# A change to a kernel

A Trainium2 kernel in raw Bass. Each change is traced through the code before it is run; then its result is given, and at the end why.

## The inputs

From the reference program:

~~~python
kernel_name = 'mk_decoder_postln_d2_seqx_r8_3a38f2'
~~~

The reference program's inputs, by name, type and shape:

~~~text
x: float32 [16, 64, 512]
ctx_4096: float32 [16, 64, 512]
mask_1x1xSxS2_ff0: float32 [1, 1, 64, 64]
L0_attn_wq: float32 [4096, 512]
L0_attn_wk: float32 [1024, 512]
L0_attn_wv: float32 [1024, 512]
L0_attn_wo: float32 [512, 4096]
L0_xattn_Wq: float32 [512, 64]
L0_xattn_Wkv: float32 [1024, 64]
L0_xattn_Wout: float32 [64, 512]
L0_xattn_b_out: float32 [64]
L0_xattn_g: float32 [1, 64, 1]
L0_ffn_gate_q: int32 [1792, 512]
L0_ffn_gate_s: float32 [1792, 4]
L0_ffn_up_q: int32 [1792, 512]
L0_ffn_up_s: float32 [1792, 4]
L0_ffn_down_q: int32 [512, 1792]
L0_ffn_down_s: float32 [512, 14]
L1_attn_w_qkv: float32 [512, 6144]
L1_attn_w_o: float32 [4096, 512]
L1_xattn_q_proj_w: float32 [4096, 512]
L1_xattn_k_proj_w: float32 [1024, 512]
L1_xattn_v_proj_w: float32 [1024, 512]
L1_xattn_o_proj_w: float32 [512, 4096]
L1_xattn_q_norm_w: float32 [128]
L1_xattn_k_norm_w: float32 [128]
L1_ffn_W_base: float32 [512, 512]
L1_ffn_b_base: float32 [512]
L1_ffn_W_gate: float32 [8, 512]
L1_ffn_W_thr: float32 [512]
L1_ffn_b_thr: float32 [1]
L1_ffn_A_w: float32 [8, 16, 512]
L1_ffn_B_w: float32 [8, 512, 16]
~~~

## The kernel

This version passes the check below. Parts that the changes do not touch are left out, as marked.

~~~python
from contextlib import ExitStack
import concourse.bass as bass
from concourse import mybir
F32 = mybir.dt.float32
F32R = mybir.dt.float32r
I32 = mybir.dt.int32
ALU = mybir.AluOpType
ACT = mybir.ActivationFunctionType
AX_X = mybir.AxisListType.X
P = 128
B, S, DM = 16, 64, 512
TOK = B * S
NT = TOK // P
KT = DM // P
NKV, G, HD = 8, 4, 128
HALF = TOK // 2
EPS = 1e-5
# ... lines 18 to 31 left out
def units(rms):
    q = [("q", g, n) for n in range(2) for g in range(G)]
    if rms:
        return [("kv", 0, n) for n in range(4)] + q
    return [("k", 0, 0), ("k", 0, 1)] + q + [("v", 0, 0), ("v", 0, 1)]
def events(text):
    out = []
    for word in text.split():
        age = word.count("-")
        word = word.rstrip("-")
        out.append((word[:2], int(word[2:]), age))
# ... lines 43 to 55 stand in the diff
    return [e for e in ev if attend or not e[2]]
def later(events, kinds, by):
    out, held = [], []
    for e in events:
# ... lines 60 to 68 left out
def program(nc, a):
    with ExitStack() as ctx:
# ... lines 71 to 74 left out
        X = keep("X", [P, NT * DM])
# ... lines 76 to 85 left out
        onecol = keep("onecol", [P, 16])
        banks = ctx.enter_context(nc.psum_tensor("banks", [P, 8 * 512], F32))
        pb = [banks[:, i * 512:(i + 1) * 512] for i in range(8)]
# ... lines 89 to 91 left out
        with ExitStack() as sa:
            def sb(name, shape, dt=F32):
                return sa.enter_context(nc.sbuf_tensor(name, shape, dt))
# ... lines 95 to 98 left out
            kst = sb("kst", [P, NT, HD])
            sq = sb("sq", [P, 8, 2 * S])
# ... lines 101 to 103 left out
            vh = sb("vh", [P, NT, HD], F32R)
            vl = sb("vl", [P, NT, HD], F32R)
# ... lines 106 to 109 left out
            vst = sb("vst", [P, NT, HD])
# ... lines 111 to 115 left out
            junk = sb("junk", [P, HD])
            kss = sb("kss", [P, NT])
            kms = sb("kms", [P, NT])
            rk = sb("rk", [P, NT])
            qms = sb("qms", [P, 4, 8])
# ... lines 121 to 126 stand in the diff
            x_wraw = sb("x_wraw", [P, 2, XW])
            x_wh = sb("x_wh", [P, 2, XW], F32R)
            x_wl = sb("x_wl", [P, 2, XW], F32R)
# ... lines 130 to 165 left out
            def sb(name, shape, dt=F32):
                return sf.enter_context(nc.sbuf_tensor(name, shape, dt))
# ... lines 168 to 177 left out
        with ExitStack() as sg:
            def sb(name, shape, dt=F32):
                return sg.enter_context(nc.sbuf_tensor(name, shape, dt))
# ... lines 181 to 196 left out
            g_ws = sb("g_ws", [P, 2, NT])
            g_wr = sb("g_wr", [P, NT])
# ... lines 199 to 205 stand in the diff
            (w_hi, w_lo), (x_hi, x_lo) = w, x
            nc.tensor.matmul(out, w_hi, x_hi, start=start, stop=False)
            nc.tensor.matmul(out, w_hi, x_lo, start=False, stop=False)
            return nc.tensor.matmul(out, w_lo, x_hi, start=False, stop=stop)
        def xtile(t):
            return X[:, t * DM:(t + 1) * DM] if isinstance(t, int) else X[:, bass.ds(t * DM, DM)]
        const_in = sem("const_in")
# ... lines 213 to 227 left out
        LN_NORMS = {"attn0": 0, "xattn0": 1, "ffn0": 2, "attn1": 3, "xattn1": 4, "ffn1": 5}
# ... lines 229 to 236 left out
            w_hi=48, w_ready=48,
            vt_done=16, v_hi=16, v_ready=16,
# ... lines 239 to 245 stand in the diff
        ld_b = sem("ld_b")
        xs = {n: sem("x_" + n) for n in (
            "w0", "w1", "w2", "wneg", "wsp", "wos", "woc", "u", "u_out", "bm", "bc", "zero", "cin", "ctin0", "ctin1", "xhi", "xsp", "chi",
            "csp", "k", "kneg", "kexp", "kt", "ekt", "g", "gt", "m", "krz", "mr", "q", "qmax", "qsub", "qexp",
            "qsum", "qrec", "qn", "qt", "qcp", "out", "oc", "osq", "var", "sd", "rd", "y", "r", "xcp")}
        fs = {n: sem("f_" + n) for n in (
# ... lines 252 to 258 stand in the diff
        def dve_norm_stats(dve, name, t, src):
            n = 8 * LN_NORMS[name]
# ... lines 261 to 264 left out
            nc.vector.tensor_scalar(var_eps[:, t:t + 1], mv[:, t, 1:2], EPS, None, ALU.add).then_inc(ln_stat, 1)
# ... lines 266 to 270 left out
        def dve_normalise(dve, name, t, src, dst):
            dve.wait_ge(ln_rstd, 8 * LN_NORMS[name] + t + 1)
            nc.vector.tensor_scalar(dst, src, mv[:, t, 0:1], rstd[:, t:t + 1],
                                    ALU.subtract, ALU.mult).then_inc(ln_done, 1)
# ... lines 275 to 292 left out
        class Stage:
            def __init__(self, name, index, rms, before, w_in, w_out, bias_in, per_head_bias, scale):
                self.name, self.index, self.rms, self.before = name, index, rms, before
                self.w_in, self.w_out, self.bias_in = w_in, w_out, bias_in
                self.per_head_bias, self.scale = per_head_bias, scale
                self.units = units(rms)
                self.k_c, self.v_c, self.q_c = (0, 1, 2) if rms else (0, 5, 1)
            def unit_read(self, i, u):
                if u < 0:
                    i, u = i - 1, u + 12
                if self.rms:
# ... lines 304 to 308 left out
            def last_unit_of(self, c):
                if self.rms and c < 2:
# ... lines 311 to 314 left out
            def need(self, eng, name, n):
                if isinstance(n, int) and n <= 0:
                    return
                eng.wait_ge(*self.at(name, n))
        stages = [
            Stage("attn0", 0, False, None, a["a0_in"], a["a0_out"], a["causal"], False, HD ** -0.5),
            Stage("attn1", 1, False, "ffn0", a["a1_in"], a["a1_out"], a["alibi"], True, HD ** -0.5),
# ... lines 322 to 325 left out
        def spread_rows(col):
            return col.rearrange("p (c o) -> p c o", o=1).to_broadcast([P, 8, S])
# ... lines 328 to 336 left out
        def sp_attention(sp, st):
# ... lines 338 to 354 left out
            if st.before:
                sp.wait_ge(*stage_end(st.before))
            if st.name == "attn0":
# ... lines 358 to 363 left out
                sp.dma_start(ident[:, :], a["ident"]).then_inc(const_in, 16)
            if not st.per_head_bias:
                sp.dma_start(bias[:, 0, :], st.bias_in).then_inc(ld_b, 16)
# ... lines 367 to 372 stand in the diff
                sp.dma_start(X[:, :].rearrange("p (t d) -> p t d", t=NT), a["x"]).then_inc(x_in, 16)
            load_bias(0)
            st.need(sp, "w_ready", 5)
            load_w(0, 5, 4)
            def step(i, more):
                if more:
# ... lines 379 to 384 left out
                for c in range(4):
                    if more:
# ... lines 387 to 390 left out
                if more:
# ... lines 392 to 395 left out
            with sp.Fori(1, NKV - 1) as i:
                step(i, True)
            step(NKV - 1, False)
        def pe_attention(pe, st):
            def unit(i, u):
# ... lines 401 to 414 left out
                else:
                    for m in range(2):
                        t = 2 * n + m
                        for k in range(KT):
                            last = mm3(bank[:, 2 * m * HD:2 * (m + 1) * HD],
# ... lines 420 to 422 left out
            def scores(i, pair):
                wait(pe, *st.unit_read(i, (7 if st.rms else 5) + 4 * (pair // 2)))
                if st.rms:
                    st.need(pe, "kt_ready", 2 * i + 2)
                st.need(pe, "s_out", 4 * i + pair)
                for c in range(2):
                    for m in range(4):
                        col = pair * 2 * P + m * S
                        last = nc.tensor.matmul(pb[2][:, (4 * c + m) * S:(4 * c + m + 1) * S],
                                                q_sb[:, 4 * (pair % 2) + m, c * P:(c + 1) * P], k_sb[:, col:col + S],
# ... lines 433 to 446 stand in the diff
                    st.need(pe, "ss_out", 4 * i)
                else:
# ... lines 449 to 452 left out
            def transpose_v(i, n):
                if st.name == "attn0" and isinstance(i, int) and i == 0 and n == 0:
                    pe.wait_ge(const_in, 16)
# ... lines 456 to 481 left out
            def project_out(i, t, tail):
                st.need(pe, "o_ready", 8 * i + 2 * (t // 2) + 2)
                st.need(pe, "x_added", 8 * i + t - 1 if tail and t else 8 * i + t)
                if tail and t == 1:
                    st.need(pe, *(("ss_out", 32) if st.rms else ("v_ready", 16)))
# ... lines 487 to 494 left out
            def run(i, events, tail=False):
                for kind, n, age in events:
                    j = i - age
                    if kind == "U_":
# ... lines 499 to 505 stand in the diff
                    elif kind == "VT":
                        transpose_v(j, n)
# ... lines 508 to 512 left out
                        project_out(j, n, tail and age == 1)
            if st.name != "attn0":
                pe.wait_ge(const_set, 2)
# ... lines 516 to 521 stand in the diff
                run(i, schedule(st.rms, True, True))
            run(NKV - 1, schedule(st.rms, "last", True))
            for kind, t, age in schedule(st.rms, False, True):
                run(NKV, [(kind, t, age)], True)
# ... lines 526 to 529 left out
                if kind == "WO" and t >= 2 and st.name != "attn0":
                    pe_transpose_tile(pe, st.name, t - 2, pb[t % 2], st.unit_read(NKV, -1))
# ... lines 532 to 535 left out
            if st.name != "attn0":
                pe_transpose_tile(pe, st.name, NT - 2, pb[0], st.unit_read(NKV, -1))
# ... lines 538 to 540 left out
            if st.name != "attn0":
                pe_transpose_tile(pe, st.name, NT - 1, pb[1], st.unit_read(NKV, -1))
        def act_attention(act, st):
            def unit(i, u):
# ... lines 545 to 550 left out
                        nc.scalar.activation(junk[:, :], kst[:, 2 * n + m, :], ACT.Square,
                                             accum_out=kss[:, 2 * n + m:2 * n + m + 1]).then_inc(A["k_ss"], 1)
                    return
# ... lines 554 to 560 stand in the diff
                    nc.scalar.activation(q_sb[:, :, g * S:(g + 1) * S], bank[:, :].rearrange("p (c s) -> p c s", c=8),
                                         ACT.Copy).then_inc(A["q_free" if st.rms else "proj_free"], 1)
                else:
# ... lines 564 to 566 left out
            def k_scale(i, n):
                st.need(act, "kt_done", 2 * i + n + 1)
                st.need(act, "kf_ready", 1)
# ... lines 570 to 578 left out
            def run(i, events):
                for kind, n, age in events:
# ... lines 581 to 598 left out
                    elif kind == "WS":
                        if n == 0:
                            st.need(act, "wo_done", 8 * j)
                        act.wait_ge(ld_o[n], 16 * (NKV * st.index + j + 1))
                        nc.scalar.activation(woh[:, n, :], raw[:, n, :], ACT.Copy).then_inc(A["wo_hi"], 1)
            if st.before:
                act.wait_ge(*stage_end(st.before))
            run(0, later(schedule(st.rms, True, False), ("SC",), 2))
            run(1, later(schedule(st.rms, True, True), ("SC",), 2))
            with act.Fori(2, NKV - 1) as i:
                run(i, later(schedule(st.rms, True, True), ("SC",), 2))
            run(NKV - 1, later(schedule(st.rms, "last", True), ("SC",), 2))
            for kind, t, age in schedule(st.rms, False, True):
                run(NKV, [(kind, t, age)])
# ... lines 613 to 628 left out
        def dve_attention(dve, st):
# ... lines 630 to 638 left out
            def k_mean_square(i, n):
                st.need(dve, "k_ss", 8 * i + 2 * n + 2)
                nc.vector.tensor_scalar(kms[:, 2 * n:2 * n + 2], kss[:, 2 * n:2 * n + 2], 1.0 / HD, EPS,
                                        ALU.mult, ALU.add).then_inc(A["k_ms"], 1)
            def k_normalise(i, n):
                st.need(dve, "k_rs", 4 * i + n + 1)
                for m in range(2):
                    t = 2 * n + m
                    last = nc.vector.tensor_scalar(kst[:, t, :], kst[:, t, :], rk[:, t:t + 1], None, ALU.mult)
                last.then_inc(A["k_nrm"], 1)
            def v_low(i, n):
# ... lines 650 to 662 stand in the diff
                st.need(dve, "sc_done", 4 * i + pair + 1)
                st.need(dve, "t_done", 4 * (i - 1) + pair + 1)
                if st.per_head_bias:
# ... lines 666 to 668 left out
                if st.rms:
                    st.need(dve, "q_rs", 4 * i + 2 * (pair // 2) + 2)
                    nc.vector.tensor_tensor(rows, pb[2][:, :].rearrange("p (c s) -> p c s", c=8),
                                            spread_rows(rq[:, pair, :]), ALU.mult).then_inc(A["s_out"], 1)
                    st.need(dve, "s_out", 4 * i + pair + 1)
                    nc.vector.tensor_tensor(by_row(sc_sb, pair), by_row(sc_sb, pair), b, ALU.add).then_inc(A["s_msk"], 1)
                    st.need(dve, "s_msk", 4 * i + pair + 1)
                else:
                    for c in range(2):
                        last = nc.vector.scalar_tensor_tensor(
                            sc_sb[:, pair, 4 * c:4 * c + 4, :],
                            pb[2][:, c * 4 * S:(c + 1) * 4 * S].rearrange("p (t s) -> p t s", t=4), st.scale, b[:, c],
                            ALU.mult, ALU.add)
                    last.then_inc(A["s_out"], 1)
                    st.need(dve, "s_out", 4 * i + pair + 1)
                nc.vector.tensor_reduce(smax[:, pair, :], rows, AX_X, ALU.max).then_inc(A["s_max"], 1)
                st.need(dve, "s_max", 4 * i + pair + 1)
                nc.vector.tensor_tensor(rows, rows, spread_rows(smax[:, pair, :]), ALU.subtract).then_inc(A["s_sub"], 1)
            def sums(i, pair):
                st.need(dve, "exp_done", 4 * i + pair + 1)
                nc.vector.tensor_reduce(ssum[:, pair, :], sc_sb[:, pair, :, :], AX_X, ALU.add).then_inc(A["s_sum"], 1)
                st.need(dve, "s_sum", 4 * i + pair + 1)
                nc.vector.reciprocal(rs[:, pair, :], ssum[:, pair, :]).then_inc(A["s_rec"], 1)
            def run(i, events):
                for kind, n, age in events:
                    j = i - age
                    if kind == "U_":
                        unit(j, n)
                        if st.rms and 1 <= n < 5:
                            k_mean_square(j, n - 1)
                        if st.rms and 2 <= n < 6:
                            k_normalise(j, n - 2)
# ... lines 701 to 706 stand in the diff
                    elif kind == "SU":
                        sums(j, n)
# ... lines 709 to 719 left out
                    elif kind == "WO":
                        st.need(dve, "wo_done", 8 * j + n + 1)
                        bank = wo_bank(n, isinstance(i, int) and i == NKV and age == 1)
                        nc.vector.tensor_tensor(xtile(n), bank[:, :], xtile(n), ALU.add).then_inc(A["x_added"], 1)
# ... lines 724 to 727 left out
            def order(project, attend):
                both = []
                for e in schedule(st.rms, project, attend):
# ... lines 731 to 734 left out
            if st.before:
                dve.wait_ge(*stage_end(st.before))
# ... lines 737 to 743 stand in the diff
            run(0, order(True, False))
            if not st.before:
                dve.wait_ge(x_in, 16)
            run(1, order(True, True))
            with dve.Fori(2, NKV - 1) as i:
                run(i, order(True, True))
            run(NKV - 1, order("last", True))
            for kind, t, age in order(False, True):
                run(NKV, [(kind, t, age)])
# ... lines 753 to 756 left out
                if kind == "WO":
                    st.need(dve, "x_added", 56 + t + 1)
                    dve_norm_stats(dve, st.name, t, xtile(t))
                    if t >= 1:
                        dve_normalise(dve, st.name, t - 1, xtile(t - 1), xtile(t - 1))
# ... lines 762 to 765 left out
            dve_normalise(dve, st.name, NT - 1, xtile(NT - 1), xtile(NT - 1))
# ... lines 767 to 775 left out
        def pool_attention(pool, st):
            def split_chunk(i, c):
                slot = c if c < 5 else 4
                pool.wait_ge(ld_w[c], 16 * (NKV * st.index + i + 1))
                st.need(pool, "proj_done", 12 * (i - 1) + st.last_unit_of(c) + 1)
                src = raw[:, slot, :]
                hi, lo = (w[:, c].rearrange("p k n -> p (k n)") for w in (wh, wl))
                carry_waits(pool, pool_passed)
                nc.gpsimd.tensor_scalar(hi, src, 1.0, 0.0, ALU.mult, ALU.add).then_inc(A["w_hi"], 1)
                st.need(pool, "w_hi", 6 * i + c + 1)
                nc.gpsimd.tensor_tensor(lo, src, f32(hi), ALU.subtract).then_inc(A["w_ready"], 1)
            def split_v(i, n):
                st.need(pool, "kv_free", 4 * i + 2 * n + 2)
                st.need(pool, "pv_done", 4 * (i - 1) + 2 * n + 2)
                hi, lo, src = vh[:, 4 * n:4 * n + 4, :], vl[:, 4 * n:4 * n + 4, :], vst[:, 4 * n:4 * n + 4, :]
                carry_waits(pool, pool_passed)
                nc.gpsimd.tensor_scalar(hi, src, 1.0, 0.0, ALU.mult, ALU.add).then_inc(A["v_hi"], 1)
                st.need(pool, "v_hi", 2 * i + n + 1)
                nc.gpsimd.tensor_tensor(lo, src, f32(hi), ALU.subtract).then_inc(A["v_ready"], 1)
            def normalise(i, pair):
                st.need(pool, "s_rec", 4 * i + pair + 1)
                rows = sc_sb[:, pair, :, :]
                nc.gpsimd.tensor_tensor(rows, rows, spread_rows(rs[:, pair, :]), ALU.mult).then_inc(A["p_ready"], 1)
            def k_root(i, n):
                st.need(pool, "k_ms", 4 * i + n + 1)
                nc.gpsimd.tensor_tensor(rk[:, 2 * n:2 * n + 2], kms[:, 2 * n:2 * n + 2], mhalf[:, 0:2],
                                        ALU.pow).then_inc(A["k_rs"], 1)
            def q_root(i, j):
                n, c = j // 2, j % 2
                st.need(pool, "ss_out", 4 * i + j + 1)
                nc.gpsimd.tensor_tensor(rq[:, 2 * n:2 * n + 2, 4 * c:4 * c + 4], qms[:, 2 * n:2 * n + 2, 4 * c:4 * c + 4],
                                        mhalf[:, 0:8].rearrange("p (a m) -> p a m", a=2), ALU.pow).then_inc(A["q_rs"], 1)
# ... lines 808 to 837 stand in the diff
                        normalise(i - 1, 2)
                        normalise(i - 1, 3)
                    if more:
                        split_chunk(i + 1, 0)
                    normalise(i, 0)
                    if more:
                        split_chunk(i + 1, 1)
                    normalise(i, 1)
                    if more:
                        for c in range(2, 6):
                            split_chunk(i + 1, c)
            if st.before:
                pool.wait_ge(*stage_end(st.before))
            for c in range(2):
                split_chunk(0, c)
            if not st.before:
                pool.wait_ge(x0_ready, 4)
            for c in range(2, 6):
                split_chunk(0, c)
            step(0, False, True)
# ... lines 858 to 863 stand in the diff
                pool_split_ffn1(pool, 0)
                pool_split_ffn1(pool, 1)
# ... lines 866 to 907 left out
        X_PE = x_order("QT0' K3' KT2' M1'' Q3' KT3' QT1' OUT1'' KT4' XT''' QT2' KT5' Q0 QT3' KT6' VAR'' K0 KT7' "
                     "QT4' Q1 G0' Q2 QT5' M0' KT0 K1 QT6' G1' QT7' KT1 K2 OUT0' ")
        X_DVE = x_order("qs0' kn0' qm1' kz'' qs1' y''' m0'' kn1' sm0' bn''' qm2' kn2' xn''' qs2' sm1' kn3' m1'' "
                     "qm3' qs3' sm2' sm3' xl''' qm0 ")
        X_ACT = x_order("gt1'' qe1' kc1' qc7'' ke4' ke5' qe2' qc0' kc2' ke6' ke7' ch xhi kc3' qe3' qc1' kc4' "
                     "xh''' qc2' kc5' sq'' qc3' kc6' ln'' qc4' oc'' kc7' rd'' gt0' ke0 ke1 qc5' qe0 qc6' ke2 "
                     "kc0 ke3 ")
        X_POOL = x_order("xl2 cl en4' en5' en6' en7' r'' en0 rs'' en1 en2 cp'' en3 ")
        def x_run(eng, order, event, after=None):
# ... lines 917 to 1038 left out
        def act_xattn_setup(act, part):
# ... lines 1040 to 1054 left out
            nc.scalar.activation(x_xh[:, :], xtile(0), ACT.Copy).then_inc(xs["xhi"], 1)
        def act_xattn(act):
            act.wait_ge(xs["bc"], 1)
            def event(kind, u, q):
# ... lines 1059 to 1063 left out
                elif kind == "xhi" and not (isinstance(q, int) and q == 0):
                    wait(act, xs["q"], 8 * q)
                    nc.scalar.activation(x_xh[:, :], xtile(q), ACT.Copy).then_inc(xs["xhi"], 1)
# ... lines 1067 to 1118 left out
        def dve_xattn_setup(dve, part):
            if part == 0:
                dve.wait_ge(xs["w1"], 32)
                nc.vector.tensor_reduce(x_wos[:, :], x_wo[:, :, :], AX_X, ALU.add).then_inc(xs["wos"], 1)
                nc.vector.memset(x_eps[:, :], EPS)
                dve.wait_ge(xs["wos"], 1)
                nc.vector.scalar_tensor_tensor(
                    x_woc[:, :, :], x_wos[:, :].rearrange("p (k o) -> p k o", o=1).to_broadcast([P, 4, S]), -1.0 / S,
                    x_wo[:, :, :], ALU.mult, ALU.add).then_inc(xs["woc"], 1)
# ... lines 1128 to 1130 left out
        def dve_xattn(dve):
            def event(kind, u, q):
                pair = slice(2 * (u % 2), 2 * (u % 2) + 2)
                heads = x_e[:, pair, :].rearrange("p b (h d) -> p (b h) d", h=XH)
                if kind == "kn":
                    wait(dve, xs["k"], 8 * q + 2 * u + 2)
                    wait(dve, xs["kexp"], 8 * (q - 1) + 2 * u + 2)
                    nc.vector.tensor_reduce(x_knm[:, 2 * u:2 * u + 2], x_k2, AX_X, ALU.min).then_inc(xs["kneg"], 1)
                elif kind == "qm":
                    wait(dve, xs["q"], 8 * q + 2 * u + 2)
                    nc.vector.tensor_reduce(x_qmx[:, u % 2, :], x_q2, AX_X, ALU.max).then_inc(xs["qmax"], 1)
# ... lines 1142 to 1147 left out
                elif kind == "sm":
                    wait(dve, xs["qexp"], 4 * q + u + 1)
                    nc.vector.tensor_reduce(x_qs[:, u % 2, :], heads, AX_X, ALU.add).then_inc(xs["qsum"], 1)
# ... lines 1151 to 1170 left out
                elif kind == "y":
# ... lines 1172 to 1174 left out
                    nc.vector.scalar_tensor_tensor(x_y[:, :], x_oc[:, :], x_bg[:, 1:2], x_rd[:, :], ALU.mult,
                                                   ALU.mult).then_inc(xs["y"], 1)
                elif kind == "bn":
# ... lines 1178 to 1183 left out
                    nc.vector.tensor_scalar(var_eps[:, 0:1], mv[:, 0, 1:2], EPS, None, ALU.add).then_inc(ln_stat, 1)
                elif kind == "xn":
# ... lines 1186 to 1188 left out
                    nc.vector.tensor_scalar(x_xn[:, :], x_r[:, :], mv[:, 0, 0:1], rstd[:, 0:1],
                                            ALU.subtract, ALU.mult).then_inc(ln_done, 1)
# ... lines 1191 to 1209 left out
        def input_low(pool, q):
            wait(pool, xs["xhi"], q + 1)
            nc.gpsimd.tensor_tensor(x_xl[:, :], xtile(q), f32(x_xh[:, :]), ALU.subtract).then_inc(xs["xsp"], 1)
        def pool_xattn(pool):
            pool.wait_ge(*stage_end("attn0"))
            nc.gpsimd.memset(x_m[:, :, :, :], 0.0).then_inc(xs["zero"], 1)
            def event(kind, u, q):
# ... lines 1217 to 1221 left out
                elif kind == "en":
                    wait(pool, xs["qrec"], 4 * q + s + 1)
                    wait(pool, xs["qt"], 8 * q + u - 3)
                    nc.gpsimd.tensor_tensor(
# ... lines 1226 to 1228 left out
                        ALU.mult).then_inc(xs["qn"], 1)
                elif kind == "r":
                    wait(pool, xs["y"], q + 1)
                    wait(pool, ln_done, 8 + q)
                    nc.gpsimd.tensor_tensor(x_r[:, :], x_y[:, :], xtile(q), ALU.add).then_inc(xs["r"], 1)
# ... lines 1234 to 1236 left out
                elif kind == "cp":
                    wait(pool, ln_done, 8 + q + 1)
                    carry_waits(pool, pool_passed)
                    nc.gpsimd.tensor_copy(xtile(q), x_xn[:, :]).then_inc(xs["xcp"], 1)
# ... lines 1241 to 1245 left out
        def sp_ffn0(sp):
            def load(i):
                for c in range(3):
                    wait(sp, fs["dq"], 3 * (i - 1) + c + 1)
                    q, s = a["f_q"], a["f_s"]
                    if isinstance(i, int):
                        q, s = q[i, c], s[i:i + 1, c].to_broadcast([P, 1024])
                    else:
                        q = q[bass.ds(i, 1), c].rearrange("o p n -> p (o n)")
                        s = s[bass.ds(i, 1), c].to_broadcast([P, 1024])
# ... lines 1256 to 1269 left out
        def pe_ffn0(pe, first_half):
# ... lines 1271 to 1282 left out
            def down(i, tiles):
                for t in tiles:
                    wait(pe, fs["w"], 3 * i + 3)
                    wait(pe, fs["i"], 4 * i + (2 if t < 4 else 4))
                    wait(pe, fs["add"], 8 * i + t - 1)
# ... lines 1288 to 1316 left out
        def act_ffn0(act):
# ... lines 1318 to 1327 left out
            def step(i, before, more):
# ... lines 1329 to 1331 left out
                if before:
# ... lines 1333 to 1335 left out
                if more:
# ... lines 1337 to 1340 left out
                if more:
# ... lines 1342 to 1348 left out
        def dequantise(dve, i, c):
            wait(dve, fs[f"in{c}"], 32 * (i + 1))
            wait(dve, fs["w"], 3 * (i - 1) + c + 1)
            nc.vector.tensor_tensor(f_w[:, c, :], f_q[:, c, :], f_s[:, c, :], ALU.mult).then_inc(fs["dq"], 1)
        def dve_ffn0(dve):
            def hidden(i, u):
                wait(dve, fs["sg"], 4 * i + u + 1)
                wait(dve, fs["i"], 4 * i + u - 1)
                nc.vector.tensor_tensor(f_it[:, u % 2, :], pb[2 + u % 2][:, :], f_sg[:, u % 2, :],
                                        ALU.mult).then_inc(fs["it"], 1)
            def add(i, t):
                wait(dve, fs["dn"], 8 * i + t + 1)
                wait(dve, fs["add"], 8 * (i - 1) + t + 1 if t < 4 else 8 * i + 4)
                nc.vector.tensor_tensor(xtile(t), pb[4 + t % 2][:, :], xtile(t), ALU.add).then_inc(fs["add"], 1)
            def step(i, before, more):
                hidden(i, 0)
                hidden(i, 1)
                if before:
                    for t in range(4, NT):
                        add(i - 1, t)
                hidden(i, 2)
                if more:
                    dequantise(dve, i + 1, 0)
                hidden(i, 3)
                if not more:
                    return
                for t in range(4):
                    add(i, t)
# ... lines 1377 to 1384 left out
            for t in range(NT):
                add(NF - 1, t)
                wait(dve, fs["add"], 8 * (NF - 1) + t + 1)
                dve_norm_stats(dve, "ffn0", t, xtile(t))
                if t >= 1:
                    dve_normalise(dve, "ffn0", t - 1, xtile(t - 1), xtile(t - 1))
                if t >= 5:
                    dve_transpose_tile(dve, "ffn0", t - 5, pb[(t - 5) % 2])
            dve_normalise(dve, "ffn0", NT - 1, xtile(NT - 1), xtile(NT - 1))
# ... lines 1394 to 1399 left out
        def pool_ffn0(pool):
# ... lines 1401 to 1406 left out
            def split_context(h):
                pool.wait_ge(fs["cin"], 16 * (h + 1))
                for m in range(2):
                    k = 2 * h + m
                    carry_waits(pool, pool_passed)
                    nc.gpsimd.tensor_scalar(cTh[:, k, :], f_c[:, m, :], 1.0, 0.0, ALU.mult,
                                            ALU.add).then_inc(fs["chi"], 1)
# ... lines 1414 to 1416 left out
            def step(i, before, more):
                low_hidden(i, 0)
                low_hidden(i, 1)
                if before:
                    low_weight(pool, i, 2)
                low_hidden(i, 2)
                if more:
                    low_weight(pool, i + 1, 0)
                low_hidden(i, 3)
                if more:
# ... lines 1427 to 1445 left out
        def sp_ffn1(sp):
# ... lines 1447 to 1451 left out
            sp.wait_ge(A["wo_ready"], 96)
            sp.dma_start(g_bb[:, :], a["g_bbase"].to_broadcast([P, DM])).then_inc(gs["in3"], 16)
# ... lines 1454 to 1462 stand in the diff
            nc.gpsimd.tensor_scalar(g_h[:, cols], g_raw[:, cols], 1.0, 0.0, ALU.mult, ALU.add).then_inc(gs["hi"], 1)
            pool.wait_ge(gs["hi"], n + 1)
            nc.gpsimd.tensor_tensor(g_l[:, cols], g_raw[:, cols], f32(g_h[:, cols]),
                                    ALU.subtract).then_inc(gs["w"], 1)
        def pool_ffn1(pool):
            pool.wait_ge(gs["in3"], 32)
            for t in range(NT):
                pool.wait_ge(xt_done, 24 + t + 1)
                nc.gpsimd.tensor_tensor(xtile(t), xtile(t), g_bb[:, :], ALU.add).then_inc(gs["xb"], 1)
            for t in range(NT):
                pool_norm_root(pool, "ffn1", t)
        def dve_ffn1(dve):
# ... lines 1475 to 1479 left out
            def spread(per_tile, n):
                return per_tile.rearrange("p (t o) -> p t o", o=1).to_broadcast([P, NT, n])
            def route():
                link(nc.vector.tensor_reduce(g_mx[:, :], g_lg[:, :, 0:E_], AX_X, ALU.max))
                dve.wait_ge(gs["in3"], 32)
                nc.vector.tensor_scalar(g_e[:, :, E_:E_ + 2], g_lg[:, :, E_:E_ + 2], g_bt[:, 0:1], -1.0,
                                        ALU.add, ALU.mult)
# ... lines 1487 to 1489 left out
                nc.vector.tensor_scalar(g_sum[:, 1, :], g_e[:, :, E_], 1.0, None, ALU.add)
                link(nc.vector.tensor_reduce(g_sum[:, 0, :], g_e[:, :, 0:E_], AX_X, ALU.add))
                link(nc.vector.reciprocal(g_rec[:, :, :], g_sum[:, :, :]))
                link(nc.vector.tensor_tensor(g_ad[:, :, :], g_e[:, :, 0:E_], spread(g_rec[:, 0, :], E_), ALU.mult))
                link(nc.vector.scalar_tensor_tensor(g_w[:, :, :], spread(g_rec[:, 1, :], E_), -0.125,
                                                    g_ad[:, :, :], ALU.mult, ALU.add))
                link(nc.vector.tensor_scalar(g_w[:, :, :], g_w[:, :, :], 0.0, None, ALU.max))
                link(nc.vector.tensor_reduce(g_ws[:, 0, :], g_w[:, :, :], AX_X, ALU.add))
                link(nc.vector.tensor_scalar(g_ws[:, 1, :], g_ws[:, 0, :], 0.0, None, ALU.is_equal))
                link(nc.vector.tensor_tensor(g_ws[:, 0, :], g_ws[:, 0, :], g_ws[:, 1, :], ALU.add))
                link(nc.vector.reciprocal(g_wr[:, :], g_ws[:, 0, :]))
                link(nc.vector.tensor_tensor(g_wn[:, :, :], g_w[:, :, :], spread(g_wr[:, :], E_), ALU.mult))
            def weigh(n):
                rows = slice(4 * n, 4 * n + 4)
                dve.wait_ge(gs["hd"], 4 * n + 4)
                nc.vector.scalar_tensor_tensor(
                    g_z[:, rows, :].rearrange("p t (e r) -> p (t e) r", e=E_),
                    g_hid[:, rows, :].rearrange("p t (e r) -> p (t e) r", e=E_), 2.0,
                    g_wn[:, rows, :].rearrange("p t (e o) -> p (t e) o", o=1).to_broadcast([P, 4 * E_, R_]),
                    ALU.mult, ALU.mult).then_inc(gs["z"], 1)
# ... lines 1510 to 1513 left out
            def finish(t):
                dve.wait_ge(gs["p2"], t + 1)
                dve.wait_ge(gs["xb"], t + 1)
# ... lines 1517 to 1525 stand in the diff
            route()
            weigh(0)
# ... lines 1528 to 1536 left out
        def dve_logits(dve, t):
            dve.wait_ge(gs["p1"], t + 1)
            nc.vector.tensor_copy(g_lg[:, t, :], GATE[t % 2][:, E_ * R_:GC]
                                  ).then_inc(gs["ev"], 1)
        def act_hidden(act, t):
            act.wait_ge(gs["ev"], t + 1)
# ... lines 1543 to 1564 left out
            def transpose(n):
                pe.wait_ge(gs["z"], n + 1)
                for m in range(4):
                    last = nc.tensor.transpose(pb[6 + n][:, m * P:(m + 1) * P], g_z[:, 4 * n + m, :], ident[:, :])
                last.then_inc(gs["zt"], 1)
# ... lines 1570 to 1640 left out
        def _(pool):
            nc.gpsimd.memset(mhalf[:, :], -0.5).then_inc(const_set, 1)
            nc.gpsimd.memset(onecol[:, :], 1.0).then_inc(const_set, 1)
# ... lines 1644 to 1650 left out
def kernel(**inputs):
    import numpy as np
    import concourse.bacc as bacc
    from concourse.bass_utils import run_bass_kernel_spmd
    v = {k: np.asarray(x) for k, x in inputs.items()}
    def col(w):
        return w.T.reshape(-1, P, w.shape[0]).transpose(1, 0, 2)
    def chunks(wq, wk, wv, order):
        q = col(wq).reshape(P, KT, NKV, G, HD).transpose(2, 3, 0, 1, 4)
        k = col(wk).reshape(P, KT, NKV, 1, HD).transpose(2, 3, 0, 1, 4)
        w = col(wv).reshape(P, KT, NKV, 1, HD).transpose(2, 3, 0, 1, 4)
        parts = {"q": q, "k": k, "v": w}
        return np.concatenate([parts[o] for o in order], axis=1).reshape(NKV, 6, P, KT * HD)
    def outs(wo):
        return wo.T.reshape(NKV, G, HD, DM)
# ... lines 1666 to 1668 left out
    nq = NKV * G * HD
    wqkv = v["L1_attn_w_qkv"].T
    wkv = v["L0_xattn_Wkv"]
    twice = lambda w: np.concatenate([w, w], axis=0)
# ... lines 1673 to 1675 left out
    gu = np.stack([gq, uq]).transpose(3, 4, 2, 0, 1, 5).reshape(NF, 2, P, 1024)
    dq = v["L0_ffn_down_q"].T.reshape(NF, 1, 2, P, DM).transpose(0, 1, 3, 2, 4).reshape(NF, 1, P, 1024)
    f_q = np.concatenate([gu, dq], axis=1)
    sc = lambda s: s.T.reshape(KT, NF, 2, P)
    gus = np.stack([sc(v["L0_ffn_gate_s"]), sc(v["L0_ffn_up_s"])]).transpose(2, 3, 0, 1, 4).reshape(NF, 2, 1024)
    ds = v["L0_ffn_down_s"].T.reshape(NF, 1, 1024)
    f_s = np.concatenate([gus, ds], axis=1)
    pos = np.arange(S)
    rel = np.tile(pos[:, None] - pos[None, :], (2, 1))
    causal = np.where(rel >= 0, 0.0, NEG).astype(np.float32)
    slopes = ((2.0 ** (-8.0 / (NKV * G))) ** np.arange(1, NKV * G + 1, dtype=np.float32)).astype(np.float32)
    root = np.sqrt(np.maximum(rel, 0).astype(np.float32))
    alibi = np.where(rel[None] >= 0, -slopes[:, None, None] * root[None], np.float32(NEG)).astype(np.float32)
    alibi = alibi.reshape(NKV, G, P, S).transpose(0, 2, 1, 3).reshape(NKV, P, G * S)
    blk = np.kron(np.eye(2), np.full((S, S), 1.0 / S)).astype(np.float32)
    gate = np.concatenate([v["L1_ffn_A_w"].reshape(E_ * R_, DM), v["L1_ffn_W_gate"], v["L1_ffn_W_thr"][None],
                           np.zeros((1, DM), np.float32)], axis=0)
    up = v["L1_ffn_B_w"].transpose(0, 2, 1).reshape(E_ * R_, DM)
    data = {
# ... lines 1695 to 1697 left out
        "ctxT": cT,
        "ctxT_pair": cT.reshape(P, KT, NT, 2, S).transpose(2, 3, 0, 1, 4).reshape(NT, 2, P, KT * S),
        "ident": np.eye(P, dtype=np.float32),
# ... lines 1701 to 1706 stand in the diff
        "a1_in": chunks(wqkv[:nq], wqkv[nq:nq + NKV * HD], wqkv[nq + NKV * HD:], "kqv"),
        "a1_out": outs(v["L1_attn_w_o"].T),
        "a2_in": chunks(v["L1_xattn_q_proj_w"], v["L1_xattn_k_proj_w"], v["L1_xattn_v_proj_w"], "kvq"),
        "a2_out": outs(v["L1_xattn_o_proj_w"]),
        "x_wqk": np.stack([twice(v["L0_xattn_Wq"].T), twice(wkv[:XW].T)], axis=1),
        "x_wv": wkv[XW:].reshape(4, P, S).transpose(1, 0, 2),
        "x_wo": v["L0_xattn_Wout"].T.reshape(4, P, S).transpose(1, 0, 2),
        "x_bg": np.stack([np.tile(v["L0_xattn_b_out"], 2), np.tile(v["L0_xattn_g"].reshape(S), 2)], axis=1),
# ... lines 1715 to 1724 left out
    for name, x in data.items():
        x = np.ascontiguousarray(x)
# ... lines 1727 to 1732 left out
~~~

## The check

Each version is built for the chip and then run in the instruction-level simulator with its race detector on. The run must end, and the outputs must be finite and agree with the reference within bounds. A version can fail by a data race, a semaphore race, a deadlock, NaN or inf, wrong values, a read of memory that it has not written, or a refusal by the build. The simulator fills memory that was never written with NaN and refuses most reads of bytes that still belong to an earlier tile.

## Change 1, to the kernel above

~~~diff
--- before.py
+++ after.py
@@ -43,13 +43,16 @@
     return out
 def schedule(rms, project, attend):
     if rms:
-        ev = events("U_0 U_1 PT0- WS0- WS1- U_2 PV0- PT1- WS2- WS3- U_3 WO0- PV1- U_4 KT0 PT2- WO1- U_5 KT1 PV2- WO2- SQ0 "
-                    "U_6 PT3- U_7 WO3- SQ1 PV3- SC0 WO4- SC1 U_8 U_9 WO5- SQ2 U_10 U_11 WO6- SQ3 SC2 WO7- SC3")
+        ev = events("U_0 SS3- U_1 SC2- PT0- WS0- WS1- U_2 SC3- PV0- PT1- WS2- WS3- U_3 WO0- PV1- U_4 KT0 WO1- U_5 SQ0 KT1 PT2- "
+                    "U_6 SS0 PV2- WO2- U_7 SQ1 PT3- WO3- PV3- SS1 WO4- SC0 WO5- SC1 U_8 U_9 SQ2 WO6- SS2 U_10 U_11 SQ3 WO7-")
     else:
         ev = events("U_0 VT1- U_1 PT0- WS0- WS1- U_2 PV0- PT1- WS2- WS3- U_3 WO0- PV1- U_4 PT2- WO1- U_5 PV2- WO2- SC0 "
                     "PT3- WO3- SC1 U_6 PV3- WO4- U_7 WO5- U_8 WO6- U_9 WO7- SC2 U_10 SC3 U_11 VT0")
     if not project:
-        return events("WO6-- " + ("" if rms else "VT1- ") + "PT0- WO7-- WS0- WS1- PV0- PT1- WS2- WS3- PV1- PT2- WO0- WO1- "
+        if rms:
+            return events("WO6-- SS3- PT0- PV0- SC2- WO7-- WS0- WS1- SC3- PT1- WS2- WS3- PV1- WO0- WO1- PT2- PV2- WO2- "
+                          "PT3- WO3- PV3- WO4- WO5- WO6- WO7-")
+        return events("WO6-- VT1- PT0- WO7-- WS0- WS1- PV0- PT1- WS2- WS3- PV1- PT2- WO0- WO1- "
                       "PV2- WO2- PT3- WO3- PV3- WO4- WO5- WO6- WO7-")
     if project == "last":
         return [e for e in ev if e[0] != "WO" or e[1] < 6]
@@ -121,6 +124,10 @@
             rq = sb("rq", [P, 4, 8])
             norm_w = sb("norm_w", [P, 2])
             kfac = sb("kfac", [P, 1])
+            fold = sb("fold", [P, P + 4])
+            sq_turned = sb("sq_turned", [P, 32, 32])
+            sq_part = sb("sq_part", [P, 2, 32])
+            sq_pick = sb("sq_pick", [P, 8, 4])
         with ExitStack() as sx:
             def sb(name, shape, dt=F32):
                 return sx.enter_context(nc.sbuf_tensor(name, shape, dt))
@@ -199,7 +206,7 @@
             g_z = sb("g_z", [P, NT, P])
             g_zh = sb("g_zh", [P, NT, P], F32R)
             g_zl = sb("g_zl", [P, NT, P], F32R)
-            g_o = sb("g_o", [P, 4, DM])
+            g_o = sb("g_o", [P, NT, DM])
         def f32(ap):
             return ap.bitcast(F32)
         def mm3(out, w, x, start, stop):
@@ -239,7 +246,7 @@
         )
         A = {n: sem(n) for n in names}
         for n in ("q_sq", "k_ss", "k_ms", "k_rs", "k_nrm", "kt_done", "kt_ready", "kv_free", "q_free", "ss_done", "ss_out",
-                  "q_rs", "s_msk", "kf_ready"):
+                  "q_rs", "s_msk", "kf_ready", "sq_turn", "sq_sum", "sq_own"):
             A[n] = sem(n)
         ld_w = [sem(f"ld_w{c}") for c in range(6)]
         ld_o = [sem(f"ld_o{c}") for c in range(4)]
@@ -252,7 +259,7 @@
             "in0", "in1", "in2", "dq", "whi", "w", "gu", "sg", "it", "ihi", "i", "dn", "add", "cin", "chi", "c")}
         gs = {n: sem("g_" + n) for n in (
             "in0", "in1", "in2", "in3", "hi", "w", "p1", "ev", "hd", "ch", "exp", "z", "zt", "zhi", "zr", "p2", "res", "xb",
-            "out0", "out1", "out2", "out3")}
+            "out")}
         def stage_end(name):
             return {"attn0": (A["x_added"], 64), "xattn0": (xs["xcp"], 8), "ffn0": (fs["add"], NF * NT),
                     "attn1": (A["x_added"], 128), "xattn1": (A["x_added"], 192)}[name]
@@ -367,6 +374,7 @@
                 sp.dma_start(bias[:, 1, :], st.bias_in).then_inc(ld_b, 16)
             if st.rms:
                 sp.dma_start(norm_w[:, :], a["norm_w"]).then_inc(const_in, 16)
+                sp.dma_start(fold[:, :], a["fold"]).then_inc(const_in, 16)
             for c in range(2 if st.name == "attn0" else 0, 5):
                 load_w(0, c, c)
             if st.name == "attn0":
@@ -433,14 +441,13 @@
                                                 start=True, stop=True)
                 last.then_inc(A["sc_done"], 1)
             def square_sums(i, j):
-                st.need(pe, "q_sq", 8 * i + 2 * j + 2)
+                st.need(pe, "sq_sum", 4 * i + j + 1)
                 if j == 0:
                     st.need(pe, "kt_ready", 2 * i + 2)
                 else:
                     st.need(pe, "ss_out", 4 * i + j)
-                for m in range(8):
-                    last = nc.tensor.matmul(pb[3][:, m:m + 1], sq[:, m, :], onecol[:, 0:1], start=True, stop=True)
-                last.then_inc(A["ss_done"], 1)
+                nc.tensor.matmul(pb[3][:, 0:32], fold[:, 0:P], sq_part[:, j % 2, :], start=True,
+                                 stop=True).then_inc(A["ss_done"], 1)
             def transpose_k(i, n):
                 st.need(pe, "k_nrm", 4 * i + 2 * n + 2)
                 if n == 0:
@@ -499,7 +506,7 @@
                         unit(j, n)
                     elif kind == "SC":
                         scores(j, n)
-                    elif kind == "SQ":
+                    elif kind == "SS":
                         square_sums(j, n)
                     elif kind == "KT":
                         transpose_k(j, n)
@@ -516,6 +523,7 @@
                 pe.wait_ge(xt_ready, 8 * (2 if st.name == "attn1" else 3))
             if st.rms:
                 pe.wait_ge(fs["c"], 4)
+                pe.wait_ge(const_in, 16 * 3)
             run(0, schedule(st.rms, True, False))
             run(1, schedule(st.rms, True, True))
             with pe.Fori(2, NKV - 1) as i:
@@ -554,7 +562,7 @@
                 st.need(act, "proj_done", 12 * i + u + 1)
                 bank = pb[u % 2]
                 if st.rms:
-                    st.need(act, "ss_done", 4 * i + 2 * n + g // 2)
+                    st.need(act, "sq_turn", 4 * i + 2 * n + g // 2)
                     nc.scalar.activation(sq[:, :, g % 2 * S:(g % 2 + 1) * S],
                                          bank[:, :].rearrange("p (c s) -> p c s", c=8), ACT.Square).then_inc(A["q_sq"], 1)
                 if kind == "q":
@@ -650,13 +658,25 @@
                 st.need(dve, "v_hi", 2 * i + n + 1)
                 nc.vector.tensor_tensor(vl[:, 4 * n:4 * n + 4, :], pb[3][:, :].rearrange("p (t d) -> p t d", t=4),
                                         f32(vh[:, 4 * n:4 * n + 4, :]), ALU.subtract).then_inc(A["v_ready"], 1)
+            def q_square_sums(i, j):
+                st.need(dve, "sq_sum", 4 * i + j)
+                st.need(dve, "q_sq", 8 * i + 2 * j + 2)
+                nc.vector.transpose(sq_turned[:, :, :].rearrange("p n d -> p (n d)"),
+                                    sq[:, :, :].rearrange("p m s -> p (m s)")).then_inc(A["sq_turn"], 1)
+                st.need(dve, "ss_done", 4 * i + j - 1)
+                st.need(dve, "sq_turn", 4 * i + j + 1)
+                nc.vector.tensor_reduce(sq_part[:, j % 2, :], sq_turned[:, :, :], AX_X, ALU.add).then_inc(A["sq_sum"], 1)
             def q_mean_square(i, j):
                 n, c = j // 2, j % 2
                 st.need(dve, "ss_done", 4 * i + j + 1)
+                own = fold[:, P:P + 4].rearrange("p (o b) -> p o b", o=1).to_broadcast([P, 8, 4])
+                nc.vector.scalar_tensor_tensor(sq_pick[:, :, :], pb[3][:, 0:32].rearrange("p (m b) -> p m b", m=8), EPS,
+                                               own, ALU.add, ALU.mult).then_inc(A["sq_own"], 1)
                 st.need(dve, "q_rs", 4 * (i - 1) + j + 1)
-                nc.vector.tensor_scalar(qms[:, 2 * n:2 * n + 2, 4 * c:4 * c + 4],
-                                        pb[3][:, 0:8].rearrange("p (a m) -> p a m", a=2), 1.0 / HD, EPS,
-                                        ALU.mult, ALU.add).then_inc(A["ss_out"], 1)
+                st.need(dve, "sq_own", 4 * i + j + 1)
+                nc.vector.tensor_reduce(qms[:, 2 * n:2 * n + 2, 4 * c:4 * c + 4],
+                                        sq_pick[:, :, :].rearrange("p (a m) b -> p a m b", a=2), AX_X,
+                                        ALU.add).then_inc(A["ss_out"], 1)
             def scores(i, pair):
                 rows = sc_sb[:, pair, :, :]
                 b = bias[:, :, :].rearrange("p c (o s) -> p c o s", o=1).to_broadcast([P, 2, 4, S])
@@ -701,6 +721,8 @@
                     elif kind == "VT":
                         v_low(j, n)
                     elif kind == "SQ":
+                        q_square_sums(j, n)
+                    elif kind == "SS":
                         q_mean_square(j, n)
                     elif kind == "SC":
                         scores(j, n)
@@ -737,7 +759,7 @@
             else:
                 dve.wait_ge(const_in, 16)
             if st.rms:
-                dve.wait_ge(const_in, 16 * 2)
+                dve.wait_ge(const_in, 16 * 3)
                 nc.vector.scalar_tensor_tensor(kfac[:, :], norm_w[:, 0:1], HD ** -0.5, norm_w[:, 1:2],
                                                ALU.mult, ALU.mult).then_inc(A["kf_ready"], 1)
                 dve.wait_ge(A["kf_ready"], 1)
@@ -808,30 +830,31 @@
             def step(i, before, more):
                 if st.rms:
                     if before:
-                        normalise(i - 1, 2)
+                        q_root(i - 1, 3)
                     k_root(i, 0)
                     k_root(i, 1)
                     if before:
+                        normalise(i - 1, 2)
+                    k_root(i, 2)
+                    if before:
                         normalise(i - 1, 3)
-                    k_root(i, 2)
                     k_root(i, 3)
                     if more:
                         split_chunk(i + 1, 0)
                         split_chunk(i + 1, 1)
                     split_v(i, 0)
                     q_root(i, 0)
+                    split_v(i, 1)
                     q_root(i, 1)
-                    split_v(i, 1)
                     normalise(i, 0)
                     if more:
                         split_chunk(i + 1, 2)
                     normalise(i, 1)
+                    if more:
+                        split_chunk(i + 1, 3)
                     q_root(i, 2)
                     if more:
-                        split_chunk(i + 1, 3)
                         split_chunk(i + 1, 4)
-                    q_root(i, 3)
-                    if more:
                         split_chunk(i + 1, 5)
                 else:
                     if before:
@@ -858,6 +881,8 @@
             with pool.Fori(1, NKV - 1) as i:
                 step(i, True, True)
             step(NKV - 1, True, False)
+            if st.rms:
+                q_root(NKV - 1, 3)
             normalise(NKV - 1, 2)
             normalise(NKV - 1, 3)
             if st.name == "xattn1":
@@ -1454,9 +1479,8 @@
             sp.dma_start(g_bt[:, :], a["g_bthr"].to_broadcast([P, 1])).then_inc(gs["in3"], 16)
             for t in range(NT):
                 sp.wait_ge(ln_done, 8 * LN_NORMS["ffn1"] + t + 1)
-                sp.dma_start(a["out"][t * P:(t + 1) * P, :], g_o[:, t % 4, :]).then_inc(gs[f"out{t % 4}"], 16)
-            for h in range(4):
-                sp.wait_ge(gs[f"out{h}"], 16 * (NT // 4))
+                sp.dma_start(a["out"][t * P:(t + 1) * P, :], g_o[:, t, :]).then_inc(gs["out"], 16)
+            sp.wait_ge(gs["out"], 16 * NT)
         def pool_split_ffn1(pool, n):
             cols = G_PARTS[n]
             pool.wait_ge(gs["in0"] if n == 0 else gs["in1"] if n == 1 else gs["in2"], 16)
@@ -1517,9 +1541,7 @@
                 link(nc.vector.tensor_tensor(xtile(t), pb[t][:, :], xtile(t), ALU.add))
                 dve_norm_stats(dve, "ffn1", t, xtile(t))
             def emit(t):
-                if t >= 4:
-                    dve.wait_ge(gs[f"out{t % 4}"], 16 * (t // 4))
-                dve_normalise(dve, "ffn1", t, xtile(t), g_o[:, t % 4, :])
+                dve_normalise(dve, "ffn1", t, xtile(t), g_o[:, t, :])
             for t in range(4, NT):
                 dve_logits(dve, t)
             dve.wait_ge(gs["ev"], NT)
@@ -1701,6 +1723,7 @@
         "own_half": np.kron(np.eye(2), np.ones((S, 1))).astype(np.float32),
         "causal": causal, "alibi": alibi,
         "mask": twice(v["mask_1x1xSxS2_ff0"].reshape(S, S)),
+        "fold": np.hstack([np.tile(np.eye(32), (4, 4)) / HD, np.kron(np.eye(4), np.ones((32, 1)))]).astype(np.float32),
         "norm_w": np.stack([v["L1_xattn_q_norm_w"], v["L1_xattn_k_norm_w"]], axis=1),
         "a0_in": chunks(v["L0_attn_wq"], v["L0_attn_wk"], v["L0_attn_wv"], "kqv"),
         "a0_out": outs(v["L0_attn_wo"]),
~~~

### Trace

1. Hunks in order.
 - `schedule`: rms event list gains `SS`; `SC2-`/`SC3-` move into the next head; a separate rms tail.
 - SBUF: `fold` [P,132], `sq_turned` [P,32,32], `sq_part` [P,2,32], `sq_pick` [P,8,4]; `g_o` grows from 4 to 8 rows of DM.
 - Semaphores: adds `sq_turn`, `sq_sum`, `sq_own`; `out0..out3` become `out`.
 - SP: loads `fold` on `const_in`.
 - PE: `square_sums` becomes one matmul into `pb[3][:, 0:32]`; PE waits `const_in` 48, and so does DVE.
 - ACT: waits `sq_turn` instead of `ss_done`.
 - DVE: `q_square_sums` is new; `q_mean_square` becomes two instructions.
 - Pool: `q_root(i,3)` moves to the next step.
 - Output: stores from eight `g_o` rows, no reuse wait.
 - Host: `fold` data.

2. Arithmetic. The Trainium skill's VectorE page says the DVE transposes independent 32×32 blocks. So `sq_turned[32a+r, n, d] = sq[32a+d, 32n+r]`, and the X reduction gives block-a column sums at `sq_part[32a+r, n]`. `np.tile(np.eye(32), (4, 4)) / HD` sums over a: `pb[3][p, n]` is the mean for column 32n + p%32. With n = 4m+b, the wanted column of chunk m at partition p has b = p//32. `np.kron(np.eye(4), np.ones((32, 1)))` keeps exactly that b. `EPS` is added before the mask, so once. The result matches the old `1.0/HD, EPS`. The host array is [128, 132], as `fold` is.

3. Operand rules. The `scalar_tensor_tensor` has one PSUM input, `pb[3]`, and one SBUF input, `own`. The matmul is fp32 with K=M=128, N=32, inside one bank. The reduce reads [P,2,4,4] and writes [P,2,4]. All legal.

4. Sum chain, with J = 4i+j. ACT units for j=0 (u=4,5) wait `sq_turn` 4i; for j=1 (u=6,7) 4i+1. So `sq` is overwritten only after the previous transpose. DVE waits `q_sq` 8i+2j+2, two squares per j. `sq_turned` reuse waits `sq_sum` J; the reduce waits `sq_turn` J+1. `sq_part` slot j%2 waits `ss_done` J-1, meaning matmul J-2 finished; 4i is even, so parity carries over heads. First trip J=0,1: the values are nonpositive and skipped, with nothing to protect. At J=31 the wait is 30, and that matmul is SS1 of head 7. Closed.

5. Does anything overwrite `pb[3]` early? For j>0 PE waits `ss_out` J. For j=0 it waits `kt_ready` 2i+2, and `transpose_k` at n=0 waits `ss_out` 4i. SS3 of head i runs after U_0 of i+1, before KT0 after U_4. `ss_out` comes from the reduce, which follows `st.need(dve, "sq_own", 4 * i + j + 1)`, so the PSUM read is complete. `sq_pick` is rewritten only after a matmul that followed that `ss_out`. In the tail, `project_out` at t=1 waits `ss_out` 32, and SS3- stands before WO1-.

6. Late scores: are q and k still there? `q_sb` is rewritten by ACT at U_4 of i+1 after that unit's `proj_done`. PE issued SC3- after U_2, and the Trainium skill's TensorE page says matmuls start and complete in program order, so that `proj_done` implies SC3 has been read. `k_sb` is rewritten after `kt_done` of KT0, also behind SC3-. The score tiles wait `t_done` 4(i-1)+pair+1.

7. `rq`: pair 2 waits `q_rs` 4i+4. Pool's increments come as 0,1,2 of head i, then `q_root(i,3)` first in step i+1, keeping the order. `q_root(i,2)` rewrites rows 2..3 after `ss_out` 4i+3, far behind SC3- of i-1 on DVE, which waited on `s_out`. `qms` rewriting waits `q_rs` 4(i-1)+j+1. The last head gets `q_root(NKV - 1, 3)` before `normalise(NKV - 1, 2)`.

8. Deadlock at head boundaries? `q_root(i-1,3)` needs SS3-, which needs SQ3 of i-1 and PE past U_0 of i. U_0 needs chunks 0 and 1, split earlier in step i-1. `split_chunk(i+1,3)` ahead of `q_root(i,2)` needs U_9, issued before SS2. `split_v(i,1)` ahead of `q_root(i,1)` needs `pv_done` 4i; PV3- depends on `normalise(i-1,3)`, already done, and not on that root. SS0 on PE needs KT1 scaled, and KT1 is issued earlier.

9. `k_root(i,2)` now sits behind `normalise(i-1,2)`, and DVE at U_4 waits for it in `k_normalise`. So SU2 must come before U_4 on DVE, and SU3 before U_5. The SU placement is in left-out lines 731-734. Between SC2- and U_4 lie a dozen events, and about ten between SC3- and U_5, while ACT delays exp by only two. Nothing printed shows a cycle; this is an unseen residue.

10. Head trips. `schedule(st.rms, True, False)` drops aged events, so head 0 has no SS3-/SC2-/SC3-; trip 1 runs them with j=0. "last" drops only WO6/WO7, which the tail runs as WO6--/WO7--. The tail runs SS3-, SC2-, SC3- with j=7. WO order stays 0..7.

11. `const_in`: ident, norm_w and fold total 48; both new waits ask for the full total, so partial DMA increments cannot satisfy them. SP loads after `stage_end` of the preceding stage, so reused bytes are free. PE's and DVE's reads of `fold` are covered.

12. Output: eight DMAs on `out`, one wait at 128, the full total. Rows are no longer reused, so the removed `out{t % 4}` waits protected nothing that remains. The stage writes each row once, before `ln_done`.

13. Space: about 5 KiB is added to the attention scope and 8 KiB to the ffn1 scope; the totals cannot be formed from the printed lines. Semaphores: three added, three removed.

14. Weighing: no fault follows from printed lines. The riskiest new access is the `sq_part`/`pb[3]` double use, closed by `ss_done` 4i+j-1 and `ss_out` 4i+j. The residue is the unseen SU order and the space. The forecast is that it passes.

Verdict before the run: it passes the check (chance of passing: 80 in 100).

### Result

The version passed the check.

## Why change 1 passed

A near version deadlocked:

~~~text
DeadlockException: Deadlock detected!
simulate(): machine quiescent with 44 timeline(s) still parked — deadlock:
  core 0 I-12296: parked on SemWait { wait: SyncWait { sync_type: semaphore, id: 155, ant_name: Some("q_rs"), wait_mode: sem_ge_imm, wait_value: Some(2), wait_reg: None }, receive_overhead_ns: 7 }
  core 0 I-14147: parked on SemWait { wait: SyncWait { sync_type: semaphore, id: 119, ant_name: Some("proj_done"), wait_mode: sem_ge_imm, wait_value: Some(201), wait_reg: None }, receive_overhead_ns: 8 }
[cut]
~~~

From that version to this one:

~~~diff
--- before.py
+++ after.py
@@ -846,15 +846,14 @@
                     q_root(i, 0)
                     split_v(i, 1)
+                    q_root(i, 1)
+                    normalise(i, 0)
                     if more:
                         split_chunk(i + 1, 2)
-                    q_root(i, 1)
+                    normalise(i, 1)
                     if more:
                         split_chunk(i + 1, 3)
-                    normalise(i, 0)
+                    q_root(i, 2)
                     if more:
                         split_chunk(i + 1, 4)
-                    normalise(i, 1)
-                    q_root(i, 2)
-                    if more:
                         split_chunk(i + 1, 5)
                 else:
~~~

The easiest break is Pool's order within one head. Pool issues in order, so a wait at its head holds up everything behind it. `split_chunk(i + 1, 2)` waits for `proj_done` of U_8, chunk 2's last user. On PE, U_8 follows SC1, and `scores` for pair 1 waits `s_out` 4i+1. DVE's pair-0 scores supply that, but first wait `q_rs` 4i+2, which needs `q_root(i, 1)`. So `q_root(i, 1)` must precede `split_chunk(i + 1, 2)`. The passing lines do this, and place `normalise(i, 0)` before that split as well.

The near version put `split_chunk(i + 1, 2)` first. Its message fits head 0: `q_rs` parked at 2 is DVE's pair 0. `proj_done` parked at 201 equals 192+9: two earlier stages of 96 units, then U_8. The 192 offset is likely, since the body of `at` is not printed. The cycle is Pool → U_8 → SC1 → `s_out` → DVE → `q_rs` → `q_root(0, 1)` → Pool.

The original kernel also issued both roots before chunk 2. The rule comes from the code's waits and program order. `split_chunk(i + 1, 3)` may precede `q_root(i, 2)`, because U_9 stands before SS2 on PE. Chip behaviour was not run.

The trace in hindsight. The forecast was right, and step 8 carried it by following Pool's waits through PE. It checked `split_chunk(i+1,3)` ahead of `q_root(i,2)`, but not the tighter pair the near version exposes: chunk 2 against `q_root(i,1)`.

Step 13, "three added, three removed": counting names, `sq_turn`, `sq_sum`, `sq_own` and `out` make four added, and `out0` to `out3` four removed; the balance holds. Step 9, "now sits behind `normalise(i-1,2)`": in the old order `k_root(i,2)` already stood behind both normalises.

Step 9 rested on the unseen SU placement and step 13 on an unformed space total. The build and the finished run settle both for the simulator.

To carry over. When an in-order queue's work is reordered, follow each moved blocking wait to its producer, and check that the producer does not depend, through other engines' program order, on an instruction now queued behind that wait.
